# A change to a kernel

A Trainium2 kernel in raw Bass. Each change is traced through the code before it is run; then its result is given, and at the end why.

## The inputs

The reference program's inputs, by name, type and shape:

~~~text
x: float32 [2, 128, 512]
ctx_1024: float32 [2, 2048, 512]
mask_1x1xSxS2_ik0: int32 [1, 1, 128, 2048]
L0_xattn_Wq: float32 [512, 512]
L0_xattn_bq: float32 [512]
L0_xattn_Wk: float32 [512, 512]
L0_xattn_bk: float32 [512]
L0_xattn_Wv: float32 [512, 512]
L0_xattn_bv: float32 [512]
L0_xattn_Wo: float32 [512, 512]
L0_xattn_bo: float32 [512]
L0_attn_W_qkv: float32 [4, 512, 3072]
L0_attn_W_r: float32 [4, 512, 1024]
L0_attn_W_o: float32 [4, 1024, 512]
L0_attn_u: float32 [16, 64]
L0_attn_v: float32 [16, 64]
L0_attn_ln1_g: float32 [4, 512]
L0_attn_ln1_b: float32 [4, 512]
L0_attn_W_ff1: float32 [4, 512, 2048]
L0_attn_b_ff1: float32 [4, 2048]
L0_attn_W_ff2: float32 [4, 2048, 512]
L0_attn_b_ff2: float32 [4, 512]
L0_attn_ln2_g: float32 [4, 512]
L0_attn_ln2_b: float32 [4, 512]
L0_ffn_gate_kernel: float32 [512, 8]
L0_ffn_w0: float32 [8, 512, 2048]
L0_ffn_w1: float32 [8, 512, 2048]
L0_ffn_wo: float32 [8, 2048, 512]
~~~

## The kernel

This version passes the check below. Parts that the changes do not touch are left out, as marked.

~~~python
from contextlib import ExitStack
import concourse.bass as bass
import concourse.mybir as mybir
import numpy as np
F32 = mybir.dt.float32
F32R = mybir.dt.float32r
I32 = mybir.dt.int32
U32 = mybir.dt.uint32
ALU = mybir.AluOpType
ACT = mybir.ActivationFunctionType
X_AXIS = mybir.AxisListType.X
P = 128
B = 2
D = 512
KT = D // P
SK = 2048
CHUNK = 512
NCH = SK // CHUNK
XH, XDH = 16, 32
GROUPS = XH * XDH // P
HPG = P // XDH
# ... lines 22 to 25 left out
X_SCALE = float(1.0 / np.float32(np.sqrt(XDH)))
L_SCALE = 1.0 / 8.0
RING = 3
S_WQ, S_WK, S_WV, S_CTX = 0, 1, 2, 3
S_WO = S_CTX + B * NCH
S_LAYER = S_WO + 1
LU = 18
U_WR, U_WQ, U_WK, U_WV, U_WO, U_FF1, U_FF2 = 0, 2, 4, 6, 8, 10, 14
S_MOE = S_LAYER + L * LU
# ... lines 35 to 37 left out
assert LU % RING == 0 and EU % RING == 0 and S_LAYER % RING == 0 and S_MOE % RING == 0
def nth(s):
    return s // RING + 1
def wait_unit(eng, sem, s, iteration=0, per=0, each=1):
    eng.wait_ge(sem[s % RING], (iteration * (per // RING) + nth(s)) * each)
# ... lines 43 to 45 left out
    def sb(self, name, shape, dt=F32):
        return self.ctx.enter_context(self.nc.sbuf_tensor(name, shape, dt))
# ... lines 48 to 51 left out
def three_passes(pe, out, w_hi, w_lo, m_hi, m_lo, first, last):
    pe.matmul(out, w_hi, m_hi, start=first, stop=False)
    pe.matmul(out, w_hi, m_lo, start=False, stop=False)
    return pe.matmul(out, w_lo, m_hi, start=False, stop=last)
def split_hi(act, m, s, iteration=0, per=0, hi=None):
    wait_unit(act, m.loaded, s, iteration, per, 16)
    dst = m.w_hi[s % RING] if hi is None else hi
    act.activation(dst[:].rearrange("p k n -> p (k n)"), m.raw[:, s % RING, :], ACT.Copy).then_inc(
        m.hi_done[s % RING], 1)
def split_lo(eng, m, s, iteration=0, per=0, hi=None, lo=None):
    wait_unit(eng, m.hi_done, s, iteration, per)
    h = m.w_hi[s % RING] if hi is None else hi
    l_ = m.w_lo[s % RING] if lo is None else lo
    eng.tensor_tensor(l_[:].rearrange("p k n -> p (k n)"), m.raw[:, s % RING, :],
                      h[:].rearrange("p k n -> p (k n)").bitcast(F32), ALU.subtract).then_inc(
        m.lo_done[s % RING], 1)
# ... lines 68 to 94 left out
def ln_apply(dve, m, out, src, t):
    return dve.tensor_scalar(out, src, m.mean_var[:, t, 0:1], m.rstd[:, t:t + 1], ALU.subtract, ALU.mult)
# ... lines 97 to 109 left out
            sp_program(sp, m)
        @block.gpsimd
        def _(pool):
            pool_cross(pool, m)
            pool_layers(pool, m)
            pool_moe(pool, m)
        @block.scalar
        def _(act):
            act_cross(act, m)
            act_layers(act, m)
            act_moe(act, m)
        @block.vector
        def _(dve):
            step = Step(dve, m.dve_step)
            dve_cross(dve, m, step)
            dve_layers(dve, m, step)
            dve_moe(dve, m, step)
        @block.tensor
        def _(pe):
            pe_cross(pe, m)
            pe_layers(pe, m)
            pe_moe(pe, m)
def common_memory(m):
    m.raw = m.sb("raw", [P, RING, KT * CHUNK])
    m.w_hi = [m.sb(f"w_hi{i}", [P, KT, CHUNK], F32R) for i in range(RING)]
    m.w_lo = [m.sb(f"w_lo{i}", [P, KT, CHUNK], F32R) for i in range(RING)]
    m.loaded = m.slot_sems("loaded")
    m.hi_done = m.slot_sems("hi_done")
    m.lo_done = m.slot_sems("lo_done")
    m.ident = m.sb("ident", [P, P])
    m.earlier = m.sb("earlier", [P, P])
    m.iota = m.sb("iota", [P, P])
    m.ones = m.sb("ones", [P, P])
    m.gate_sb = m.sb("gate_sb", [P, KT, E])
    m.x_res = m.sb("x_res", [P, B, D])
    m.r_hi = m.sb("r_hi", [P, KT, P], F32R)
    m.r_lo = m.sb("r_lo", [P, KT, P], F32R)
    m.uv_sb = m.sb("uv_sb", [P, 2, H])
    m.ff1_bias_sb = m.sb("ff1_bias_sb", [P, L, DF // P])
    m.bn6 = m.sb("bn6", [P, B, 6])
    m.mean_var = m.sb("mean_var", [P, B, 2])
    m.var_eps = m.sb("var_eps", [P, B])
    m.ln_sqrt = m.sb("ln_sqrt", [P, B])
    m.root0 = m.sb("root0", [P, B])
    m.newton = m.sb("newton", [P, B])
    m.newton2 = m.sb("newton2", [P, B])
    m.rstd = m.sb("rstd", [P, B])
    (m.ident_in, m.x_in, m.vecs_in, m.vecs_in2, m.mask_in, m.r_in, m.uv_in, m.bias_in, m.gate_in,
     m.consts_in, m.ln_var, m.ln_rooted, m.dve_step, m.out_done) = m.sems(
        "ident_in x_in vecs_in vecs_in2 mask_in r_in uv_in bias_in gate_in consts_in ln_var "
        "ln_rooted dve_step out_done")
    m.bank = [m.ctx.enter_context(m.nc.psum_tensor(f"bank{i}", [P, CHUNK], F32)) for i in range(8)]
S_BANKS, T_BANKS, O_BANK = (0, 1, 2, 3), (4, 5, 7), 6
T_SLOT = (0, 1, 2, 1)
NG = B * GROUPS
def cross_memory(m):
    m.ident_r = m.sb("ident_r", [P, P], F32R)
    m.cross_vec = m.sb("cross_vec", [P, 3, KT])
    m.bo_bc = m.sb("bo_bc", [P, D])
    m.q_scale = m.sb("q_scale", [P, 1])
# ... lines 170 to 179 stand in the diff
    m.first_max = m.sb("first_max", [P, 1])
    m.q_scale_neg = m.sb("q_scale_neg", [P, 1])
    m.shift = m.sb("shift", [P, HPG])
    m.part_sum = m.sb("part_sum", [P, HPG, NCH])
    m.row_sum = m.sb("row_sum", [P, HPG])
    m.row_inv = m.sb("row_inv", [P, NG, HPG])
    m.o_feat = m.sb("o_feat", [P, NG, P])
    m.v_grp = m.sb("v_grp", [P, SK // P, P])
    outer = m.ctx
    with ExitStack() as m.ctx:
        m.k_all = m.sb("k_all", [P, KT, SK])
        m.v_all = m.sb("v_all", [P, SK // P, D])
    with ExitStack() as m.ctx:
        m.xn = m.sb("xn", [P, B, D])
        m.xT_hi = m.sb("xT_hi", [P, KT, B * P], F32R)
        m.xT_lo = m.sb("xT_lo", [P, KT, B * P], F32R)
    with ExitStack() as m.ctx:
        m.vecT_hi = m.sb("vecT_hi", [P, KT, B * P], F32R)
        m.vecT_lo = m.sb("vecT_lo", [P, KT, B * P], F32R)
        m.o_tok = m.sb("o_tok", [P, B, D])
# ... lines 200 to 215 stand in the diff
        if s >= RING:
            wait_unit(sp, m.lo_done, s - RING)
        sp.dma_start(m.raw[:, s % RING, :], src).then_inc(m.loaded[s % RING], 16)
    sp.dma_start(m.x_res[:], d["x"].rearrange("b p d -> p b d")).then_inc(m.x_in, 16)
    load(S_WQ, d["w_cross"][0])
    sp.dma_start(m.ident[:], d["consts"][0]).then_inc(m.ident_in, 16)
    sp.dma_start(m.cross_vec[:], d["cross_vecs"]).then_inc(m.vecs_in, 16)
    load(S_WK, d["w_cross"][1])
    load(S_WV, d["w_cross"][2])
    load(S_CTX, d["ctx_t"][0])
    sp.dma_start(m.v_all[:, SK // P - MASK_ROWS:, :].rearrange("p t d -> p (t d)").bitcast(I32), d["mask"]).then_inc(
        m.mask_in, 16)
    load(S_CTX + 1, d["ctx_t"][1])
    sp.dma_start(m.v_all[:, SK // P - MASK_ROWS - 1, :], d["r_t"]).then_inc(m.r_in, 16)
    sp.dma_start(m.bo_bc[:], d["bo_row"].partition_broadcast(P)).then_inc(m.vecs_in2, 16)
    sp.dma_start(m.uv_sb[:], d["uv"]).then_inc(m.uv_in, 16)
    sp.dma_start(m.ff1_bias_sb[:], d["ff1_bias"]).then_inc(m.bias_in, 16)
    sp.dma_start(m.gate_sb[:], d["gate"]).then_inc(m.gate_in, 16)
    for n in range(2, B * NCH):
        load(S_CTX + n, d["ctx_t"][n])
        if n < 5:
            if n > 2:
                sp.wait_ge(m.consts_in, (n - 2) * 16)
            sp.dma_start((m.earlier, m.iota, m.ones)[n - 2][:], d["consts"][n - 1]).then_inc(m.consts_in, 16)
    load(S_WO, d["w_cross"][3])
    for k in range(RING):
        load(S_LAYER + k, d["w_stream"][k])
    sp_layers(sp, m)
    sp_moe(sp, m)
def pool_cross(pool, m):
# ... lines 246 to 274 stand in the diff
        act.wait_ge(m.xnT_mm, b + 1)
        act.activation(m.xT_hi[:, :, b * P:(b + 1) * P], m.bank[b][:].rearrange("p (k t) -> p k t", k=KT),
                       ACT.Copy).then_inc(m.xT_hi_done, 1)
    def context(n):
        if n >= 2:
            act.wait_ge(m.v_mm, (n - 1) * KT)
        if n == NCH + 1:
            act.wait_ge(m.s_mm, GROUPS * HPG * NCH)
        split_hi(act, m, S_CTX + n, hi=ctx_slot(m, n)[0])
    context(0)
    act.wait_ge(m.vecs_in, 16)
    for f in range(KT):
        act.wait_ge(m.q_mm, f // 2 + 1)
        act.activation(m.q_feat[:, f, :], m.bank[2 + f // 2][:, (f % 2) * B * P:(f % 2 + 1) * B * P], ACT.Identity,
                       bias=m.cross_vec[:, 0, f:f + 1]).then_inc(m.q_done, 1)
    context(1)
    for b in range(B):
        if b == 1:
            context(NCH + 1)
        for n in range(b * NCH, (b + 1) * NCH):
            c = n % NCH
            for f in range(KT):
                act.wait_ge(m.k_mm, n * KT + f + 1)
                act.activation(m.k_all[:, f, c * CHUNK:(c + 1) * CHUNK], m.bank[f][:], ACT.Identity,
                               bias=m.cross_vec[:, 1, f:f + 1]).then_inc(m.k_done, 1)
            if c + 2 < NCH or n + 2 == NCH:
                context(n + 2)
        if b == 1:
            act.wait_ge(m.v_mm, (B * NCH - 1) * KT)
            split_hi(act, m, S_LAYER)
            split_hi(act, m, S_LAYER + 1)
        def transposed(g, j, c):
            act.wait_ge(m.pT_mm, (g * HPG + j) * NCH + c + 1)
            act.activation(m.probs_T[:, T_SLOT[c], :], m.bank[T_BANKS[T_SLOT[c]]][:], ACT.Copy).then_inc(m.pT_act, 1)
        def exps(g, j, first=False):
            act.wait_ge(m.shift_done, g * HPG + j + 1)
            for c in range(NCH):
                if not first:
# ... lines 313 to 330 stand in the diff
        group((b + 1) * GROUPS - 1, False)
    for b in range(B):
        act.wait_ge(m.vec_mm, b + 1)
        for k in range(KT):
            act.activation(m.vecT_hi[:, k, b * P:(b + 1) * P], m.bank[4 + b][:, k * P:(k + 1) * P], ACT.Identity,
                           bias=m.cross_vec[:, 2, k:k + 1]).then_inc(m.vec_hi, 1)
def dve_cross(dve, m, step):
    dve.wait_ge(m.x_in, 16)
    for b in range(B):
        ln_scale(dve, m, step, m.x_res[:, b, :], b, 1)
        step.wait()
# ... lines 342 to 348 stand in the diff
                          m.xT_hi[:, :, b * P:(b + 1) * P].bitcast(F32), ALU.subtract).then_inc(m.xT_lo_done, 1)
    split_lo(dve, m, S_WV)
    split_lo(dve, m, S_CTX)
    def mask_and_positions():
        dve.wait_ge(m.mask_in, 16)
        dve.tensor_scalar(m.mask_add[:], m.v_all[:, SK // P - MASK_ROWS:, :].rearrange("p t d -> p (t d)").bitcast(I32),
                          0.0, MASKED, ALU.is_equal, ALU.mult).then_inc(m.mask_ready, 1)
        dve.wait_ge(m.mask_ready, 1)
        step.done(dve.tensor_reduce(m.mask_max[:], m.mask_add[:].bitcast(F32), X_AXIS, ALU.max))
        step.wait()
        dve.tensor_scalar(m.q_scale_neg[:], m.mask_max[:], 0.0, -X_SCALE, ALU.is_equal, ALU.mult)
        dve.tensor_scalar(m.q_scale[:], m.mask_max[:], 0.0, X_SCALE, ALU.is_equal, ALU.mult).then_inc(m.q_scale_done, 1)
        positions = m.v_all[:, SK // P - MASK_ROWS - 1, :]
        dve.wait_ge(m.r_in, 16)
        dve.tensor_copy(m.r_hi[:].rearrange("p k t -> p (k t)"), positions).then_inc(m.r_hi_done, 1)
# ... lines 364 to 371 stand in the diff
        dve.wait_ge(m.qz_zeroed, 1)
        dve.wait_ge(m.q_done, KT)
        dve.wait_ge(m.q_scale_done, 1)
# ... lines 375 to 389 stand in the diff
        def maximum(g, j, c):
            dve.wait_ge(m.s_mm, (g * HPG + j) * NCH + c + 1)
            dve.tensor_reduce(m.part_max[:, c:c + 1], m.bank[S_BANKS[c]][:], X_AXIS, ALU.max).then_inc(m.max_done, 1)
            if c == NCH - 2:
                dve.wait_ge(m.max_done, (g * HPG + j) * NCH + c + 1)
                dve.tensor_reduce(m.first_max[:], m.part_max[:, 0:NCH - 1], X_AXIS, ALU.max).then_inc(m.first_max_done, 1)
        def shift(g, j):
            dve.wait_ge(m.first_max_done, g * HPG + j + 1)
            dve.wait_ge(m.max_done, (g * HPG + j + 1) * NCH)
            dve.scalar_tensor_tensor(m.shift[:, j:j + 1], m.part_max[:, NCH - 1:NCH], m.first_max[:], m.q_scale_neg[:],
                                     ALU.max, ALU.mult).then_inc(m.shift_done, 1)
        def transposed(g, j, c):
            dve.wait_ge(m.pT_mm, (g * HPG + j) * NCH + c + 1)
            dve.tensor_copy(m.probs_T[:, T_SLOT[c], :], m.bank[T_BANKS[T_SLOT[c]]][:]).then_inc(m.pT_dve, 1)
        def total(g, j):
            dve.wait_ge(m.exp_done, (g * HPG + j + 1) * NCH)
            dve.tensor_reduce(m.row_sum[:, j:j + 1], m.part_sum[:, j, :], X_AXIS, ALU.add).then_inc(m.sum_done, 1)
# ... lines 407 to 422 stand in the diff
                    queries(g + 1, j - 1)
                    if j > 1:
                        dve.wait_ge(m.pv_mm, (g * HPG + j - 1) * NCH)
                        values(g + 1, j - 2)
            dve.wait_ge(m.sum_done, (g + 1) * HPG)
            dve.reciprocal(m.row_inv[:, bass.ds(g, 1), :].rearrange("p g h -> p (g h)"), m.row_sum[:]).then_inc(
                m.inv_done, 1)
            dve.wait_ge(m.pv_mm, (g + 1) * HPG * NCH)
            dve.tensor_copy(m.o_feat[:, bass.ds(g, 1), :].rearrange("p g t -> p (g t)"), m.bank[O_BANK][:, 0:P]).then_inc(
                m.o_copied, 1)
            if more:
                values(g + 1, HPG - 1)
        for n in range(b * NCH, (b + 1) * NCH):
            for t in range(KT):
                dve.wait_ge(m.v_mm, n * KT + t + 1)
                dve.tensor_copy(m.v_all[:, (n % NCH) * KT + t, :], m.bank[4 + t][:]).then_inc(m.v_done, 1)
            if n == 0:
                mask_and_positions()
            if n % NCH == NCH - 2:
# ... lines 442 to 455 stand in the diff
    dve.wait_ge(m.inv_done, NG)
    for b in range(B):
        dve.wait_ge(m.oT_mm, b + 1)
        dve.tensor_tensor(m.o_tok[:, b, :].rearrange("p (h d) -> p h d", h=XH),
                          m.bank[b][:].rearrange("p (h d) -> p h d", h=XH),
                          m.row_inv[:, b * GROUPS:(b + 1) * GROUPS, :].rearrange("p g h -> p (g h)").unsqueeze(
                              2).to_broadcast([P, XH, XDH]), ALU.mult).then_inc(m.oT_done, 1)
    for b in range(B):
        for k in range(KT):
            dve.wait_ge(m.vec_hi, (b + 1) * KT)
            dve.scalar_tensor_tensor(m.vecT_lo[:, k, b * P:(b + 1) * P], m.bank[4 + b][:, k * P:(k + 1) * P],
                                     m.cross_vec[:, 2, k:k + 1], m.vecT_hi[:, k, b * P:(b + 1) * P].bitcast(F32),
                                     ALU.add, ALU.subtract).then_inc(m.vec_lo, 1)
    dve.wait_ge(m.bo_added, B)
    for b in range(B):
        dve.wait_ge(m.o_mm, b + 1)
        dve.tensor_tensor(m.x_res[:, b, :], m.bank[2 + b][:], m.x_res[:, b, :], ALU.add).then_inc(m.x1_done, 1)
def pe_transpose4(pe, m, bank, blocks, identity):
    for t, src in enumerate(blocks):
        last = pe.transpose(bank[:, t * P:(t + 1) * P], src, identity)
    return last
def pe_cross(pe, m):
    pe.wait_ge(m.ident_in, 16)
    for b in range(B):
        pe.wait_ge(m.xn_ready, b + 1)
        pe_transpose4(pe, m, m.bank[b], [m.xn[:, b, k * P:(k + 1) * P] for k in range(KT)], m.ident[:]).then_inc(
            m.xnT_mm, 1)
    wait_unit(pe, m.lo_done, S_WQ)
    pe.wait_ge(m.xT_lo_done, B)
# ... lines 485 to 491 stand in the diff
    for b in range(B):
        for n in range(b * NCH, (b + 1) * NCH):
            c_hi, c_lo = ctx_slot(m, n)
            wait_unit(pe, m.lo_done, S_CTX + n)
            if n == 0:
                wait_unit(pe, m.lo_done, S_WK)
                wait_unit(pe, m.lo_done, S_WV)
                pe.wait_ge(m.q_done, KT)
            for f in range(KT):
                if n % NCH:
                    pe.wait_ge(m.k_done, (n - 1) * KT + f + 1)
                for k in range(KT):
                    last = three_passes(pe, m.bank[f][:], m.w_hi[1][:, k, f * P:(f + 1) * P],
                                        m.w_lo[1][:, k, f * P:(f + 1) * P], c_hi[:, k, :], c_lo[:, k, :],
                                        k == 0, k == KT - 1)
                last.then_inc(m.k_mm, 1)
            if n == NCH:
                pe.wait_ge(m.o_copied, GROUPS)
            for t in range(KT):
                if n % NCH:
                    pe.wait_ge(m.v_done, (n - 1) * KT + t + 1)
                for k in range(KT):
                    last = three_passes(pe, m.bank[4 + t][:], c_hi[:, k, t * P:(t + 1) * P],
                                        c_lo[:, k, t * P:(t + 1) * P], m.w_hi[2][:, k, :], m.w_lo[2][:, k, :],
                                        k == 0, k == KT - 1)
                last.then_inc(m.v_mm, 1)
        pe.wait_ge(m.k_done, (b + 1) * NCH * KT)
        pe.wait_ge(m.v_done, (b + 1) * NCH * KT)
        pe.wait_ge(m.mask_ready, 1)
        pe.wait_ge(m.ident_ready, 1)
# ... lines 522 to 535 stand in the diff
                          m.ident[:]).then_inc(m.pT_mm, 1)
        def values(g, j, c):
            if j == 0 and c == 0:
                pe.wait_ge(m.v_part_done, (g + 1) * HPG)
            pe.wait_ge((m.pT_act, m.pT_dve)[c // 2], (g * HPG + j) * 2 + c % 2 + 1)
            rows = slice(j * XDH, (j + 1) * XDH)
            for t in range(KT):
                last = pe.matmul(m.bank[O_BANK][rows, 0:P], m.v_grp[:, c * KT + t, rows],
                                 m.probs_T[:, T_SLOT[c], t * P:(t + 1) * P], start=(c == 0 and t == 0),
                                 stop=(c == NCH - 1 and t == KT - 1), tile_position=(0, j * XDH))
            last.then_inc(m.pv_mm, 1)
        def group(g, more):
            for j in range(1, HPG + 1):
                ahead = (g, j) if j < HPG else (g + 1, 0) if more else None
                def ahead_scores(c):
                    if ahead:
                        scores(*ahead, c)
                ahead_scores(0)
                if j > 1:
                    values(g, j - 2, 3)
                ahead_scores(1)
                transposed(g, j - 1, 0)
                ahead_scores(2)
                values(g, j - 1, 0)
                ahead_scores(3)
                transposed(g, j - 1, 1)
                transposed(g, j - 1, 2)
                values(g, j - 1, 1)
                transposed(g, j - 1, 3)
                values(g, j - 1, 2)
            values(g, HPG - 1, 3)
        for c in range(NCH):
            scores(b * GROUPS, 0, c, first=True)
        with pe.Fori(0, GROUPS - 1) as fb:
            group(fb + b * GROUPS, True)
        group((b + 1) * GROUPS - 1, False)
    pe.wait_ge(m.o_copied, NG)
    for b in range(B):
        pe_transpose4(pe, m, m.bank[b], [m.o_feat[:, b * GROUPS + k, :] for k in range(GROUPS)], m.ident[:]).then_inc(
            m.oT_mm, 1)
    for b in range(B):
        pe.wait_ge(m.oT_done, b + 1)
        pe_transpose4(pe, m, m.bank[4 + b], [m.o_tok[:, b, k * P:(k + 1) * P] for k in range(KT)], m.ident[:]).then_inc(
            m.vec_mm, 1)
    wait_unit(pe, m.lo_done, S_WO)
    slot = S_WO % RING
    for b in range(B):
        pe.wait_ge(m.vec_lo, (b + 1) * KT)
        for k in range(KT):
            last = three_passes(pe, m.bank[2 + b][:], m.vecT_hi[:, k, b * P:(b + 1) * P],
                                m.vecT_lo[:, k, b * P:(b + 1) * P], m.w_hi[slot][:, k, :], m.w_lo[slot][:, k, :],
                                k == 0, k == KT - 1)
        last.then_inc(m.o_mm, 1)
ROW_G1, ROW_B1, ROW_BF, ROW_G2, ROW_B2 = range(5)
SG = 8
KR_BANKS, HT_BANKS = (4, 5), (0, 1)
Q_BANKS, K_BANKS, V_BANKS = (6, 7, 2, 3), (0, 1, 4, 5), (6, 7, 2, 3)
SC_BANKS, PT_BANKS, PV_BANKS = (0, 1, 4, 5), (6, 7), (2, 3)
WO_BANKS, H1T_BANKS, FF2_BANKS = (0, 1), (4, 5), (0, 1)
FF1_BANKS, FF1_TOK_BANKS = (4, 5, 0, 1, 6, 7, 2, 3), (6, 7, 2, 3)
# ... lines 596 to 598 left out
def layer_memory(m):
    m.rows = m.sb("rows", [P, 5, D])
# ... lines 601 to 605 left out
    m.p_lay = m.sb("p_lay", [P, SG, CHUNK])
    m.pT_lay = m.sb("pT_lay", [P, 2, CHUNK])
# ... lines 608 to 613 left out
    m.ff_t = m.sb("ff_t", [P, 2, CHUNK])
# ... lines 615 to 632 left out
def sp_layers(sp, m):
    sp.wait_ge(m.uv_in, 16)
    with sp.Fori(0, L) as i:
        for k in range(RING, LU + RING):
            wait_unit(sp, m.lo_done, S_LAYER + k - RING, i, LU)
            sp.dma_start(m.raw[:, k % RING, :], m.dram["w_stream"][bass.ds(i * LU + k, 1)].rearrange(
                "a p n -> (a p) n")).then_inc(m.loaded[k % RING], 16)
            if k == U_WK:
                sp.wait_ge(m.h_ready, (i + 1) * B)
                sp.dma_start(m.rows[:], m.dram["layer_rows"][bass.ds(i, 1)].rearrange(
                    "a r d -> (a r) d").partition_broadcast(P)).then_inc(m.rows_in, 16)
def pool_layers(pool, m):
    split_lo(pool, m, S_LAYER + 2)
    with pool.Fori(0, L) as i:
        for k in range(RING, LU + RING):
            split_lo(pool, m, S_LAYER + k, i, LU)
# ... lines 649 to 652 left out
def act_layers(act, m):
    act.wait_ge(m.o_mm, B)
    split_hi(act, m, S_LAYER + 2)
# ... lines 656 to 659 left out
    with act.Fori(0, L) as i:
        def unit(k):
            act.wait_ge(*unit_used(m, k - RING, i))
            split_hi(act, m, S_LAYER + k, i, LU)
        for u in range(2):
            act.wait_ge(m.kr_mm, i * 2 + u + 1)
            act.activation(m.ff_t[:, u, :], m.bank[KR_BANKS[u]][:], ACT.Copy).then_inc(m.kr_tok_done, 1)
# ... lines 667 to 669 left out
            act.activation(m.hT_hi[:, :, u * P:(u + 1) * P], by_block(m.bank[HT_BANKS[u]]), ACT.Copy).then_inc(
                m.hT_hi_done, 1)
        unit(RING + 1)
        for u in range(2):
            act.wait_ge(m.krT_mm, i * 2 + u + 1)
            for b in range(B):
                last = act.activation(m.k_stack[DH:P, 8 * u + 1:8 * u + 8:2, b * P:(b + 1) * P],
                                      by_block(m.bank[KR_BANKS[u]])[DH:P], ACT.Copy)
# ... lines 678 to 689 left out
        for o in range(4):
            act.wait_ge(m.lk_mm, i * 4 + o + 1)
            act.activation(m.k_stack[0:DH, 4 * o + 1:4 * o + 4:2, :], pairs(m.bank[K_BANKS[o]])[DH:P],
                           ACT.Copy).then_inc(m.lk_act, 1)
            if o % 2:
                unit(7 + o // 2)
        def values(u):
            act.wait_ge(m.lv_mm, i * 4 + 2 * u + 2)
            act.activation(m.v_tok[:, 1, u * CHUNK:(u + 1) * CHUNK], m.bank[V_BANKS[2 * u + 1]][:],
                           ACT.Copy).then_inc(m.lv_act, 1)
# ... lines 700 to 707 left out
        def transposed(g):
# ... lines 709 to 711 left out
            act.activation(m.pT_lay[:, 1, :], m.bank[PT_BANKS[1]][:], ACT.Copy).then_inc(m.lpT_odd, 1)
        def vector_hi(q):
            b, half = q // 2, q % 2
            act.wait_ge(m.lpv_mm, i * SG + 2 * q + 2)
            act.activation(m.vT_hi[:, 4 * half:4 * half + 4, b * P:(b + 1) * P], by_block(m.bank[PV_BANKS[half]]),
                           ACT.Copy).then_inc(m.vT_hi_done, 1)
# ... lines 718 to 733 left out
        def normed_hi(b):
            act.wait_ge(m.h1T_mm, i * B + b + 1)
            act.activation(m.hT_hi[:, :, b * P:(b + 1) * P], by_block(m.bank[H1T_BANKS[b]]), ACT.Copy).then_inc(
# ... lines 737 to 742 left out
        for n in range(2):
            act.wait_ge(m.ff1_tok_mm, i * FF1_TOK + n + 1)
            act.activation(m.p_lay[:, n, :], m.bank[FF1_TOK_BANKS[n]][:], ACT.Copy).then_inc(m.ff1_tok_act, 1)
# ... lines 746 to 763 left out
def dve_layers(dve, m, step):
# ... lines 765 to 770 left out
    with dve.Fori(0, L) as i:
        own = Step(dve, m.dve_step_l, 0, i, 32)
        for b in range(B):
            dve.wait_ge(m.hT_hi_done, i * B + b + 1)
            dve.tensor_tensor(m.hT_lo[:, :, b * P:(b + 1) * P], by_block(m.bank[HT_BANKS[b]]),
                              m.hT_hi[:, :, b * P:(b + 1) * P].bitcast(F32), ALU.subtract).then_inc(m.hT_lo_done, 1)
# ... lines 777 to 782 left out
        for o in range(4):
            dve.wait_ge(m.lq_mm, i * 4 + o + 1)
            heads = slice(4 * o, 4 * o + 4, 2)
            for w in range(2):
                last = dve.tensor_tensor(m.q_stack[w * DH:(w + 1) * DH, heads, :], pairs(m.bank[Q_BANKS[o]])[0:DH],
# ... lines 788 to 793 left out
        def values(u):
            dve.wait_ge(m.lv_mm, i * 4 + 2 * u + 1)
            dve.tensor_copy(m.v_tok[:, 0, u * CHUNK:(u + 1) * CHUNK], m.bank[V_BANKS[2 * u]][:]).then_inc(m.lv_dve, 1)
# ... lines 797 to 815 left out
        def vector_lo(q):
            b, half = q // 2, q % 2
            dve.wait_ge(m.vT_hi_done, i * 4 + q + 1)
            hi = m.vT_hi[:, 4 * half:4 * half + 4, b * P:(b + 1) * P]
            dve.tensor_tensor(m.vT_lo[:, 4 * half:4 * half + 4, b * P:(b + 1) * P], by_block(m.bank[PV_BANKS[half]]),
                              hi.bitcast(F32), ALU.subtract).then_inc(m.vT_lo_done, 1)
# ... lines 822 to 839 left out
        def layer_norm(dst, t, n, g, b, sem):
# ... lines 841 to 843 left out
            own.done(dve.scalar_tensor_tensor(src, src, m.mean_var[:, t, 0:1], m.rows[:, g, :], ALU.subtract, ALU.mult))
            own.wait()
            dve.scalar_tensor_tensor(dst[:, t, :], src, m.rstd[:, t:t + 1], m.rows[:, b, :], ALU.mult, ALU.add).then_inc(
# ... lines 847 to 849 left out
        for b in range(B):
# ... lines 851 to 854 left out
            dve.tensor_tensor(m.hT_lo[:, :, b * P:(b + 1) * P], by_block(m.bank[H1T_BANKS[b]]),
                              m.hT_hi[:, :, b * P:(b + 1) * P].bitcast(F32), ALU.subtract).then_inc(m.h1T_lo, 1)
# ... lines 857 to 859 left out
        for f in range(FF1_OUTS):
            dve.wait_ge(m.relu_done, i * FF1_OUTS + f + 1)
            hi = m.ff_hi[:, 2 * f:2 * f + 2, :].rearrange("p k t -> p (k t)")
            dve.tensor_copy(hi, m.ff_t[:, f % 2, :]).then_inc(m.ff_hi_done, 1)
            dve.wait_ge(m.ff_hi_done, i * FF1_OUTS + f + 1)
            dve.tensor_tensor(m.ff_lo[:, 2 * f:2 * f + 2, :].rearrange("p k t -> p (k t)"), m.ff_t[:, f % 2, :],
                              hi.bitcast(F32), ALU.subtract).then_inc(m.ff_lo_done, 1)
        for b in range(B):
            dve.wait_ge(m.ff2_mm, i * B + b + 1)
            own.done(dve.tensor_tensor(m.s_tok[:, b, :], m.bank[FF2_BANKS[b]][:], m.rows[:, ROW_BF, :], ALU.add))
# ... lines 870 to 886 left out
def pe_layers(pe, m):
    wait_unit(pe, m.lo_done, S_WO)
    pe.wait_ge(m.x1_done, B)
    pe.wait_ge(m.r_ready, 1)
    with pe.Fori(0, L) as i:
        def unit(k):
            wait_unit(pe, m.lo_done, S_LAYER + k, i, LU)
            return m.w_hi[k % RING], m.w_lo[k % RING]
        for u in range(2):
            w_hi, w_lo = unit(U_WR + u)
            for k in range(KT):
                last = three_passes(pe, m.bank[KR_BANKS[u]][:], m.r_hi[:, k, :], m.r_lo[:, k, :], w_hi[:, k, :],
                                    w_lo[:, k, :], k == 0, k == KT - 1)
# ... lines 900 to 908 left out
        def by_feature(unit0, banks, sem, free):
            for o in range(4):
                if o % 2 == 0:
                    w_hi, w_lo = unit(unit0 + o // 2)
                free(o)
                for q in range(2):
                    cols = slice((2 * (o % 2) + q) * P, (2 * (o % 2) + q + 1) * P)
                    for k in range(KT):
                        last = three_passes(pe, m.bank[banks[o]][:, q * B * P:(q + 1) * B * P], w_hi[:, k, cols],
                                            w_lo[:, k, cols], m.hT_hi[:, k, :], m.hT_lo[:, k, :],
# ... lines 919 to 926 left out
        def value_rows(u, b):
            w_hi, w_lo = unit(U_WV + u)
            pe.wait_ge(m.lq_act, i * 4 + 2 * u + b + 1)
            pe.wait_ge(m.lq_dve, i * 4 + 2 * u + b + 1)
            for k in range(KT):
                last = three_passes(pe, m.bank[V_BANKS[2 * u + b]][:], m.hT_hi[:, k, b * P:(b + 1) * P],
                                    m.hT_lo[:, k, b * P:(b + 1) * P], w_hi[:, k, :], w_lo[:, k, :],
# ... lines 934 to 984 left out
        for b in range(B):
            for u in range(2):
                w_hi, w_lo = unit(U_WO + u)
                if u == 0:
                    pe.wait_ge(m.vT_lo_done, i * 4 + 2 * b + 2)
                for k in range(KT):
                    if (b, u, k) == (1, 1, KT - 1):
                        normed_by_feature(0)
                    last = three_passes(pe, m.bank[WO_BANKS[b]][:], m.vT_hi[:, KT * u + k, b * P:(b + 1) * P],
                                        m.vT_lo[:, KT * u + k, b * P:(b + 1) * P], w_hi[:, k, :], w_lo[:, k, :],
# ... lines 995 to 997 left out
                elif b == B - 1:
                    last.then_inc(m.wo_half, 1)
        def hidden_by_token(n):
            u, b = FF1_TOK_ORDER[n]
            w_hi, w_lo = unit(U_FF1 + u)
            for k in range(KT):
                if n == 1 and k == 2:
                    normed_by_feature(1)
                last = three_passes(pe, m.bank[FF1_TOK_BANKS[n]][:], m.hT_hi[:, k, b * P:(b + 1) * P],
                                    m.hT_lo[:, k, b * P:(b + 1) * P], w_hi[:, k, :], w_lo[:, k, :],
# ... lines 1008 to 1016 left out
        def hidden_by_feature(f):
            w_hi, w_lo = unit(U_FF1 + f // 2)
            for q in range(2):
                cols = slice((2 * (f % 2) + q) * P, (2 * (f % 2) + q + 1) * P)
                for k in range(KT):
                    last = three_passes(pe, m.bank[FF1_BANKS[f]][:, q * B * P:(q + 1) * B * P], w_hi[:, k, cols],
                                        w_lo[:, k, cols], m.hT_hi[:, k, :], m.hT_lo[:, k, :], k == 0, k == KT - 1)
# ... lines 1024 to 1035 left out
        for u, b in ((0, 0), (0, 1), (1, 0), (1, 1), (2, 0), (3, 0), (2, 1), (3, 1)):
            w_hi, w_lo = unit(U_FF2 + u)
            pe.wait_ge(m.ff_lo_done, i * FF1_OUTS + 2 * u + 2)
            for k in range(KT):
                last = three_passes(pe, m.bank[FF2_BANKS[b]][:], m.ff_hi[:, KT * u + k, b * P:(b + 1) * P],
                                    m.ff_lo[:, KT * u + k, b * P:(b + 1) * P], w_hi[:, k, :], w_lo[:, k, :],
# ... lines 1042 to 1044 left out
            elif b == B - 1:
# ... lines 1046 to 1048 left out
QUARTERS = F // CHUNK
E_RING = 2 * RING
UP_UNITS = [k for k, (name, _) in enumerate(E_ORDER) if name != "wo"]
DOWN_UNITS = [k for k, (name, _) in enumerate(E_ORDER) if name == "wo"]
UP_BANKS, HIDDEN_BANK, Y_BANK, XG_BANKS = (0, 2), 4, 5, (6, 7)
BELOW_ALL = -3e38
def moe_memory(m):
# ... lines 1056 to 1091 left out
    more = range(RING, E_RING)
    m.raw_more = m.sb("raw_more", [P, RING, KT * CHUNK])
    m.e_raw = [m.raw[:, s, :] for s in range(RING)] + [m.raw_more[:, s, :] for s in range(RING)]
    m.e_hi = m.w_hi + [m.sb(f"w_hi{s}", [P, KT, CHUNK], F32R) for s in more]
    m.e_lo = m.w_lo + [m.sb(f"w_lo{s}", [P, KT, CHUNK], F32R) for s in more]
    m.e_loaded = m.loaded + m.slot_sems("loaded_more")
    m.e_hi_done = m.hi_done + m.slot_sems("hi_done_more")
    m.e_lo_done = m.lo_done + m.slot_sems("lo_done_more")
# ... lines 1100 to 1103 left out
    m.silu = m.sb("silu", [P, 2, CHUNK])
    m.hidden = m.sb("hidden", [P, 2, CHUNK])
    m.hidden_hi = m.sb("hidden_hi", [P, 2, CHUNK], F32R)
    m.hidden_lo = m.sb("hidden_lo", [P, 2, CHUNK], F32R)
# ... lines 1108 to 1119 left out
    before = S_MOE // RING if e_slot(k) < RING else 0
    eng.wait_ge(sem[e_slot(k)], (i * (EU // E_RING) + before + k // E_RING + 1) * each)
def e_split_hi(act, m, k, i):
    s = e_slot(k)
    e_wait(act, m.e_loaded, k, i, 16)
    act.activation(m.e_hi[s][:].rearrange("p k n -> p (k n)"), m.e_raw[s], ACT.Copy).then_inc(m.e_hi_done[s], 1)
def e_split_lo(eng, m, k, i):
    s = e_slot(k)
    e_wait(eng, m.e_hi_done, k, i)
    eng.tensor_tensor(m.e_lo[s][:].rearrange("p k n -> p (k n)"), m.e_raw[s],
                      m.e_hi[s][:].rearrange("p k n -> p (k n)").bitcast(F32), ALU.subtract).then_inc(m.e_lo_done[s], 1)
# ... lines 1131 to 1145 left out
        after = sp.value_load(m.expert_of[0:1, bass.ds(i + 1, 1)], min_val=0, max_val=E - 1)
# ... lines 1147 to 1161 left out
def act_moe(act, m):
    for t in range(B):
        ln_root(act, m, 2 * L + 3, t)
    for b in range(B):
        act.wait_ge(m.xn2_ready, b + 1)
        act.activation(m.xn_hi[:, b, :], m.xn_tok[:, b, :], ACT.Copy).then_inc(m.xn2_hi, 1)
# ... lines 1168 to 1171 left out
    def gathered(e):
        act.wait_ge(m.gather_mm, e * 2 + 1)
        act.activation(m.xg_hi[:], by_block(m.bank[XG_BANKS[0]]), ACT.Copy).then_inc(m.xg_hi_done, 1)
    gathered(0)
    with act.Fori(0, turns(act, m)) as i:
# ... lines 1177 to 1182 left out
        def hidden(j):
            act.wait_ge(m.hiddenT_mm, i * QUARTERS + j + 1)
            act.activation(m.hidden_hi[:, j % 2, :], m.bank[HIDDEN_BANK][:], ACT.Copy).then_inc(m.hidden_hi_done, 1)
# ... lines 1186 to 1189 left out
        act.activation(m.pick_T[:].rearrange("p b t -> p (b t)"), m.bank[HIDDEN_BANK][:, 0:B * P], ACT.Copy).then_inc(
# ... lines 1191 to 1209 left out
        act.activation(m.y_hi[:], m.bank[Y_BANK][:], ACT.Copy).then_inc(m.y_hi_done, 1)
        unit(17)
def dve_moe(dve, m, step):
# ... lines 1213 to 1220 left out
    for b in range(B):
        dve.wait_ge(m.xn2_hi, b + 1)
        dve.tensor_tensor(m.xn_lo[:, b, :], m.xn_tok[:, b, :], m.xn_hi[:, b, :].bitcast(F32), ALU.subtract).then_inc(
# ... lines 1224 to 1233 left out
    for scores, best, first, chosen in ((m.logits, m.best1, m.first1, m.chosen1), (m.rest, m.best2, m.first2, m.chosen2)):
# ... lines 1235 to 1237 left out
        do(dve.tensor_reduce(first[:], m.candidate[:], X_AXIS, ALU.min))
        do(dve.tensor_tensor(chosen[:], m.candidate[:], over_experts(first), ALU.is_equal))
# ... lines 1240 to 1242 left out
    dve.tensor_tensor(m.gap[:], m.best2[:], m.best1[:], ALU.subtract).then_inc(m.gap_done, 1)
# ... lines 1244 to 1270 left out
    for r in range(EXTRA):
# ... lines 1272 to 1274 left out
        do(dve.tensor_tensor(m.crowded[:, r + 1, :], m.crowded[:, r, :], m.extra[:, r, :], ALU.subtract))
    extra_turns = slice(E, E + EXTRA)
# ... lines 1277 to 1287 left out
    with dve.Fori(0, turns(dve, m)) as i:
# ... lines 1289 to 1296 left out
        def hidden_lo(j):
            dve.wait_ge(m.hidden_hi_done, i * QUARTERS + j + 1)
            dve.tensor_tensor(m.hidden_lo[:, j % 2, :], m.bank[HIDDEN_BANK][:], m.hidden_hi[:, j % 2, :].bitcast(F32),
                              ALU.subtract).then_inc(m.hidden_lo_done, 1)
# ... lines 1301 to 1315 left out
        dve.tensor_tensor(m.y_lo[:], m.bank[Y_BANK][:], m.y_hi[:].bitcast(F32), ALU.subtract).then_inc(m.y_lo_done, 1)
# ... lines 1317 to 1322 left out
def pe_moe(pe, m):
# ... lines 1324 to 1344 left out
        for part, bank in ((m.xn_hi, m.bank[XG_BANKS[0]]), (m.xn_lo, m.bank[XG_BANKS[1]])):
# ... lines 1346 to 1352 left out
    with pe.Fori(0, turns(pe, m)) as i:
# ... lines 1354 to 1356 left out
        def up(j):
# ... lines 1358 to 1360 left out
            for q in range(2):
                w_hi, w_lo = unit(UP_UNITS[2 * j + q])
                if q == 0 and j >= 2:
                    pe.wait_ge(m.hidden_done, i * QUARTERS + j - 1)
                for k in range(KT):
                    last = three_passes(pe, m.bank[UP_BANKS[j % 2] + q][:], m.xg_hi[:, k, :], m.xg_lo[:, k, :],
                                        w_hi[:, k, :], w_lo[:, k, :], k == 0, k == KT - 1)
# ... lines 1368 to 1376 left out
        def down(j):
            w_hi, w_lo = unit(DOWN_UNITS[j])
            pe.wait_ge(m.hidden_lo_done, i * QUARTERS + j + 1)
            for k in range(KT):
                cols = slice(k * P, (k + 1) * P)
                last = three_passes(pe, m.bank[Y_BANK][:], m.hidden_hi[:, j % 2, cols], m.hidden_lo[:, j % 2, cols],
                                    w_hi[:, k, :], w_lo[:, k, :], j == 0 and k == 0, j == QUARTERS - 1 and k == KT - 1)
# ... lines 1384 to 1409 left out
def _blocks(w, rows):
    return w.reshape(rows // P, P, -1).transpose(1, 0, 2)
# ... lines 1412 to 1417 left out
def kernel(**inputs):
# ... lines 1419 to 1422 left out
    unit = (P, KT * CHUNK)
    w_cross = c(np.stack([_blocks(a[f"L0_xattn_{n}"].T, D).reshape(unit) for n in ("Wq", "Wk", "Wv", "Wo")]))
    ctx_t = c(a["ctx_1024"].reshape(B, NCH, CHUNK, KT, P).transpose(0, 1, 4, 3, 2).reshape(B * NCH, *unit))
    def units(w, rows):
        r, n = w.shape
        return [_blocks(w[i:i + D, j:j + CHUNK], D).reshape(unit) for i in range(0, r, D) for j in range(0, n, CHUNK)]
# ... lines 1429 to 1461 left out
~~~

## The check

Each version is built for the chip and then run in the instruction-level simulator with its race detector on. The run must end, and the outputs must be finite and agree with the reference within bounds. A version can fail by a data race, a semaphore race, a deadlock, NaN or inf, wrong values, a read of memory that it has not written, or a refusal by the build. The simulator fills memory that was never written with NaN and refuses most reads of bytes that still belong to an earlier tile.

## Change 1, to the kernel above

~~~diff
--- before.py
+++ after.py
@@ -170,10 +170,8 @@
     m.mask_max = m.sb("mask_max", [P, 1])
     m.mask_add = m.sb("mask_add", [P, SK], F32R)
     m.q_feat = m.sb("q_feat", [P, KT, B * P])
-    m.qz_hi = m.sb("qz_hi", [P, HPG, P], F32R)
-    m.qz_lo = m.sb("qz_lo", [P, HPG, P], F32R)
-    m.k_hi = m.sb("k_hi", [P, KT, CHUNK], F32R)
-    m.k_lo = m.sb("k_lo", [P, KT, CHUNK], F32R)
+    m.q_quad = m.sb("q_quad", [P, HPG, P], F32R)
+    m.k_quad = [m.sb(f"k_quad{i}", [P, KT, CHUNK], F32R) for i in range(2)]
     m.probs = m.sb("probs", [P, NCH, CHUNK])
     m.probs_T = m.sb("probs_T", [P, len(T_BANKS), CHUNK])
     m.part_max = m.sb("part_max", [P, NCH])
@@ -200,16 +198,18 @@
     m.ctx = outer
     (m.ident_ready, m.xn_ready, m.xnT_mm, m.xT_hi_done, m.xT_lo_done, m.q_mm, m.q_done, m.mask_ready,
      m.r_hi_done, m.r_ready, m.qz_zeroed, m.bo_added, m.q_scale_done, m.k_mm, m.k_done, m.v_mm, m.v_done,
-     m.k_hi_done, m.k_lo_done, m.qz_hi_done, m.qz_done, m.s_mm, m.max_done, m.first_max_done,
+     m.k_hi_done, m.k_lo_done, m.k_hi2_done, m.qz_hi_done, m.qz_done, m.s_mm, m.max_done, m.first_max_done,
      m.shift_done, m.exp_done, m.pT_mm, m.pT_dve, m.pT_act, m.pv_mm, m.sum_done, m.inv_done,
      m.o_copied, m.v_part_done, m.oT_mm, m.oT_done, m.vec_mm, m.vec_hi, m.vec_lo, m.o_mm, m.x1_done) = m.sems(
         "ident_ready xn_ready xnT_mm xT_hi_done xT_lo_done q_mm q_done mask_ready r_hi_done r_ready "
-        "qz_zeroed bo_added q_scale_done k_mm k_done v_mm v_done k_hi_done k_lo_done qz_hi_done qz_done "
+        "qz_zeroed bo_added q_scale_done k_mm k_done v_mm v_done k_hi_done k_lo_done k_hi2_done qz_hi_done qz_done "
         "s_mm max_done first_max_done shift_done exp_done pT_mm pT_dve pT_act pv_mm sum_done "
         "inv_done o_copied v_part_done oT_mm oT_done vec_mm vec_hi vec_lo o_mm x1_done")
+def quadrant(j):
+    return slice(j % HPG * XDH, (j % HPG + 1) * XDH)
 MASK_ROWS = SK // D
 def ctx_slot(m, n):
-    return (m.w_hi[0], m.w_lo[0]) if n % 2 == 0 else (m.k_hi, m.k_lo)
+    return (m.w_hi[0], m.w_lo[0]) if n % 2 == 0 else (m.k_quad[0], m.k_quad[1])
 def sp_program(sp, m):
     d = m.dram
     def load(s, src):
@@ -246,29 +246,43 @@
     split_lo(pool, m, S_WK)
     def context(n):
         split_lo(pool, m, S_CTX + n, hi=ctx_slot(m, n)[0], lo=ctx_slot(m, n)[1])
-    def keys(g):
-        for c in range(NCH):
-            pool.wait_ge(m.k_hi_done, g * NCH + c + 1)
-            pool.tensor_tensor(m.k_lo[:, c, :], m.k_all[:, g - b * GROUPS, c * CHUNK:(c + 1) * CHUNK],
-                               m.k_hi[:, c, :].bitcast(F32), ALU.subtract).then_inc(m.k_lo_done, 1)
+    def heads_done(n):
+        pool.wait_ge(m.k_lo_done, n * NCH)
+    def keys(g, first=False):
+        for j in range(HPG):
+            if not (first and j == 0):
+                heads_done(g * HPG + j)
+            for c in range(NCH):
+                pool.wait_ge(m.k_hi_done, (g * HPG + j) * NCH + c + 1)
+                pool.tensor_tensor(m.k_quad[j % 2][quadrant(j + 1), c, :],
+                                   m.k_all[quadrant(j), g - b * GROUPS, c * CHUNK:(c + 1) * CHUNK],
+                                   m.k_quad[j % 2][quadrant(j), c, :].bitcast(F32), ALU.subtract).then_inc(
+                    m.k_lo_done, 1)
     for b in range(B):
         for n in range(b * NCH + 1, (b + 1) * NCH):
             context(n)
         if b == 0:
-            keys(0)
+            wait_unit(pool, m.lo_done, S_CTX + NCH - 1)
+            keys(0, first=True)
+            heads_done(HPG)
             context(NCH)
+            wait_unit(pool, m.lo_done, S_CTX + NCH)
         else:
             split_lo(pool, m, S_LAYER)
             split_lo(pool, m, S_LAYER + 1)
+            wait_unit(pool, m.lo_done, S_LAYER + 1)
             keys(GROUPS)
+            heads_done((GROUPS + 1) * HPG)
             split_lo(pool, m, S_WO)
+            wait_unit(pool, m.lo_done, S_WO)
         with pool.Fori(0, GROUPS - 1) as fb:
             keys(fb + b * GROUPS + 1)
+        heads_done((b + 1) * GROUPS * HPG)
 def act_cross(act, m):
     act.wait_ge(m.x_in, 16)
     for t in range(B):
         ln_root(act, m, 1, t)
-    split_hi(act, m, S_WQ, hi=m.k_hi)
+    split_hi(act, m, S_WQ, hi=m.k_quad[0])
     split_hi(act, m, S_WK)
     split_hi(act, m, S_WV)
     for b in range(B):
@@ -313,18 +327,32 @@
                     act.wait_ge(m.pT_mm, (g * HPG + j - 1) * NCH + c + 1)
                 act.activation(m.probs[:, c, :], m.bank[S_BANKS[c]][:], ACT.Exp, bias=m.shift[:, j:j + 1],
                                scale=m.q_scale[:, 0:1], accum_out=m.part_sum[:, j, c:c + 1]).then_inc(m.exp_done, 1)
+        def keys(g, j, first=False):
+            if not first:
+                act.wait_ge(m.s_mm, (g * HPG + j - 1) * NCH)
+            act.activation(m.k_quad[j % 2][quadrant(j + 2), :, :].rearrange("p c n -> p (c n)"),
+                           m.k_all[quadrant(j), g - b * GROUPS, :], ACT.Copy).then_inc(m.k_hi2_done, 1)
         def group(g, more):
             for j in range(1, HPG):
                 transposed(g, j - 1, 0)
                 transposed(g, j - 1, 1)
                 exps(g, j)
+                if j + 2 < HPG:
+                    keys(g, j + 2)
+                elif more:
+                    keys(g + 1, j + 2 - HPG)
             transposed(g, HPG - 1, 0)
             transposed(g, HPG - 1, 1)
             if more:
                 exps(g + 1, 0)
+                keys(g + 1, 2)
+        act.wait_ge(m.v_mm, (b + 1) * NCH * KT)
+        act.wait_ge(m.k_done, (b + 1) * NCH * KT)
+        keys(b * GROUPS, 0, first=True)
+        keys(b * GROUPS, 1, first=True)
         exps(b * GROUPS, 0, first=True)
+        keys(b * GROUPS, 2)
         if b == 1:
-            act.wait_ge(m.v_mm, B * NCH * KT)
             split_hi(act, m, S_WO)
         with act.Fori(0, GROUPS - 1) as fb:
             group(fb + b * GROUPS, True)
@@ -342,7 +370,7 @@
         ln_apply(dve, m, m.xn[:, b, :], m.x_res[:, b, :], b).then_inc(m.xn_ready, 1)
     dve.wait_ge(m.ident_in, 16)
     dve.tensor_copy(m.ident_r[:], m.ident[:]).then_inc(m.ident_ready, 1)
-    split_lo(dve, m, S_WQ, hi=m.k_hi, lo=m.k_lo)
+    split_lo(dve, m, S_WQ, hi=m.k_quad[0], lo=m.k_quad[1])
     for b in range(B):
         dve.wait_ge(m.xT_hi_done, b + 1)
         dve.tensor_tensor(m.xT_lo[:, :, b * P:(b + 1) * P], m.bank[b][:].rearrange("p (k t) -> p k t", k=KT),
@@ -364,8 +392,7 @@
         dve.wait_ge(m.r_hi_done, 1)
         dve.tensor_tensor(m.r_lo[:].rearrange("p k t -> p (k t)"), positions,
                           m.r_hi[:].rearrange("p k t -> p (k t)").bitcast(F32), ALU.subtract).then_inc(m.r_ready, 1)
-        dve.memset(m.qz_hi[:].bitcast(U32), 0)
-        dve.memset(m.qz_lo[:].bitcast(U32), 0).then_inc(m.qz_zeroed, 1)
+        dve.memset(m.q_quad[:].bitcast(U32), 0).then_inc(m.qz_zeroed, 1)
         dve.wait_ge(m.vecs_in2, 16)
         for b in range(B):
             dve.tensor_tensor(m.x_res[:, b, :], m.x_res[:, b, :], m.bo_bc[:], ALU.add).then_inc(m.bo_added, 1)
@@ -375,15 +402,15 @@
         dve.wait_ge(m.r_ready, 1)
     for b in range(B):
         def queries(g, j):
-            rows = slice(j * XDH, (j + 1) * XDH)
-            q = m.q_feat[rows, g - b * GROUPS, b * P:(b + 1) * P]
-            dve.tensor_copy(m.qz_hi[rows, j, :], q).then_inc(m.qz_hi_done, 1)
+            q = m.q_feat[quadrant(j), g - b * GROUPS, b * P:(b + 1) * P]
+            dve.tensor_copy(m.q_quad[quadrant(j), j, :], q).then_inc(m.qz_hi_done, 1)
+            dve.tensor_copy(m.q_quad[quadrant(j + 1), j, :], q)
             dve.wait_ge(m.qz_hi_done, g * HPG + j + 1)
-            dve.tensor_tensor(m.qz_lo[rows, j, :], q, m.qz_hi[rows, j, :].bitcast(F32), ALU.subtract).then_inc(
-                m.qz_done, 1)
-        def keys(g, c):
-            dve.tensor_copy(m.k_hi[:, c, :], m.k_all[:, g - b * GROUPS, c * CHUNK:(c + 1) * CHUNK]).then_inc(
-                m.k_hi_done, 1)
+            dve.tensor_tensor(m.q_quad[quadrant(j + 2), j, :], q, m.q_quad[quadrant(j), j, :].bitcast(F32),
+                              ALU.subtract).then_inc(m.qz_done, 1)
+        def keys(g, j, c):
+            dve.tensor_copy(m.k_quad[j % 2][quadrant(j), c, :],
+                            m.k_all[quadrant(j), g - b * GROUPS, c * CHUNK:(c + 1) * CHUNK]).then_inc(m.k_hi_done, 1)
         def values(g, j):
             cols = bass.ds((g - b * GROUPS) * P + j * XDH, XDH)
             dve.tensor_copy(m.v_grp[:, :, j * XDH:(j + 1) * XDH], m.v_all[:, :, cols]).then_inc(m.v_part_done, 1)
@@ -407,16 +434,16 @@
         def group(g, more):
             for j in range(1, HPG + 1):
                 ahead = (g, j) if j < HPG else (g + 1, 0) if more else None
-                swap = j == HPG - 1 and more
+                later = (g, j + 2) if j + 2 < HPG else (g + 1, j + 2 - HPG) if more else None
                 if ahead:
                     for c in range(NCH):
                         maximum(*ahead, c)
-                        if swap and c < NCH - 1:
-                            keys(g + 1, c)
+                        if later and c < NCH - 1:
+                            keys(*later, c)
                     shift(*ahead)
                 transposed(g, j - 1, 2)
-                if swap:
-                    keys(g + 1, NCH - 1)
+                if later:
+                    keys(*later, NCH - 1)
                 transposed(g, j - 1, 3)
                 total(g, j - 1)
                 if more:
@@ -442,14 +469,17 @@
                 for j in range(HPG):
                     queries(b * GROUPS, j)
         dve.wait_ge(m.k_done, (b + 1) * NCH * KT)
-        for c in range(NCH):
-            keys(b * GROUPS, c)
+        for j in range(2):
+            for c in range(NCH):
+                keys(b * GROUPS, j, c)
         dve.wait_ge(m.v_done, (b + 1) * NCH * KT)
         for j in range(HPG):
             values(b * GROUPS, j)
         for c in range(NCH):
             maximum(b * GROUPS, 0, c)
         shift(b * GROUPS, 0)
+        for c in range(NCH):
+            keys(b * GROUPS, 2, c)
         with dve.Fori(0, GROUPS - 1) as fb:
             group(fb + b * GROUPS, True)
         group((b + 1) * GROUPS - 1, False)
@@ -485,7 +515,7 @@
     for f in range(KT):
         for k in range(KT):
             last = three_passes(pe, m.bank[2 + f // 2][:, (f % 2) * B * P:(f % 2 + 1) * B * P],
-                                m.k_hi[:, k, f * P:(f + 1) * P], m.k_lo[:, k, f * P:(f + 1) * P],
+                                m.k_quad[0][:, k, f * P:(f + 1) * P], m.k_quad[1][:, k, f * P:(f + 1) * P],
                                 m.xT_hi[:, k, :], m.xT_lo[:, k, :], k == 0, k == KT - 1)
         if f % 2:
             last.then_inc(m.q_mm, 1)
@@ -522,14 +552,13 @@
         def scores(g, j, c, first=False):
             if not first:
                 pe.wait_ge(m.exp_done, (g * HPG + j - 1) * NCH + c + 1)
-            if j == 0:
-                pe.wait_ge(m.k_lo_done, g * NCH + c + 1)
+            pe.wait_ge(m.k_lo_done, (g * HPG + j) * NCH + c + 1)
             if c == 0:
+                pe.wait_ge(m.k_hi2_done, g * HPG + j + 1)
                 pe.wait_ge(m.qz_done, g * HPG + j + 1)
             bank = m.bank[S_BANKS[c]][:]
             pe.matmul(bank, m.ident_r[:], m.mask_add[:, c * CHUNK:(c + 1) * CHUNK], start=True, stop=False)
-            three_passes(pe, bank, m.qz_hi[:, j, :], m.qz_lo[:, j, :], m.k_hi[:, c, :], m.k_lo[:, c, :],
-                         False, True).then_inc(m.s_mm, 1)
+            pe.matmul(bank, m.q_quad[:, j, :], m.k_quad[j % 2][:, c, :], start=False, stop=True).then_inc(m.s_mm, 1)
         def transposed(g, j, c):
             pe.wait_ge(m.exp_done, (g * HPG + j) * NCH + c + 1)
             pe_transpose4(pe, m, m.bank[T_BANKS[T_SLOT[c]]], [m.probs[:, c, t * P:(t + 1) * P] for t in range(KT)],
~~~

### Trace

1. Hunks in order.
 - `cross_memory`: `qz_hi`, `qz_lo`, `k_hi`, `k_lo` become `q_quad` [P,4,P] and `k_quad[0..1]` [P,4,512], all F32R.
 - Semaphores: `k_hi2_done` is added; the new `quadrant(j)` gives 32 rows; `ctx_slot` for odd n is `k_quad[0]`, `k_quad[1]`.
 - Pool: `keys` subtracts per head and shifts the output one quadrant; `heads_done` and `wait_unit` self-waits are added.
 - ACT: WQ's hi goes to `k_quad[0]`; the new `keys` writes quadrant j+2; the waits on `v_mm` and `k_done` come before it.
 - DVE: WQ's lo, the memset, `queries`, `keys` per head, and `later` in `group`.
 - PE: the query projection operands, and `scores` with one matmul in place of three.

2. Algebra. For head j, `q_quad[:, j, :]` holds q_hi in quadrants j and j+1, q_lo in j+2, and the memset's zero in j+3. `k_quad[j % 2]` holds k_hi in j, k_lo in j+1, k_hi in j+2. The contraction over 128 rows gives q_hi·k_hi + q_hi·k_lo + q_lo·k_hi, the three old passes. At j=3 the quadrants are 3, 0, 1 and zero in 2; `j % HPG` wraps it. The k_hi copy in j+2 comes from ACT rather than DVE; any rounding difference would only be multiplied by q_lo.

3. Is quadrant j+3 of `k_quad` finite, since 0·NaN would be NaN? For head 0 it is rows 96–127 of `k_quad[0]`, last filled by `split_hi` of context 3. For head 1 it is rows 0–31 of `k_quad[1]`, filled by `split_lo` of context 3. For head j≥2 it is the k_lo of head j-2, whose quadrant (j-2)+1 is j+3 modulo 4. All are written and finite. The zero of `q_quad` is never overwritten: slot j always gets the same three quadrants, and DVE waits on `qz_zeroed`.

4. Operand legality. Every start partition is 0, 32, 64 or 96 with 32 rows. Both inputs of DVE's subtract, `q` and `q_quad[quadrant(j), j, :]`, start in quadrant j, and so do both inputs of Pool's; VectorE's two-quadrant hang condition concerns inputs, so the shifted output does not raise it. The Trainium skill does not say that a Pool output may not start elsewhere than its inputs; its GPSIMD page does warn that consecutive Pool instructions are no barrier between cores. That warning is tested in step 7.

5. `queries`: the middle copy to quadrant j+1 has no increment. Can PE read it early? It precedes, on DVE, the subtract that increments `qz_done`. VectorE is stated to be strict FIFO and a held instruction follows the pipe's drain, so the later completion covers the copy's write for PE. The read of `q_quad[quadrant(j), j]` is behind `qz_hi_done >= g*HPG+j+1`. Overwriting: `queries(g+1, j-1)` comes after `maximum(*ahead, c)` for head j, whose `s_mm` values include all of head j-1. Closed.

6. DVE `keys`, first trips. Before attention b=0: heads 0 and 1, `k_hi_done` 1..8. PE's last readers of `k_quad` are context 3's k and v matmuls; DVE has itself waited `v_mm >= 16` in the v copy loop, and `k_done >= 16`. Head 2 follows all four `maximum(0, 0, c)`, so `s_mm >= 4` frees `k_quad[0]`: `k_hi_done` 9..12. In `group(0)`, j=1: `maximum(0,1,c)` waits `s_mm >= 4+c+1`, then `keys(0,3,c)` writes chunk c of `k_quad[1]`, which head 1 has finished with. The last chunk comes after `transposed(g, 0, 2)`, still after `maximum(.., 3)`. j=2 gives (1,0), j=3 gives (1,1), j=4 gives (1,2). The last group gives only (g,3). Order is strictly by head; each batch makes 64 increments, matching `(g*HPG+j)*NCH+c+1`.

7. Pool. Head j, chunk c waits `k_hi_done` for exactly that chunk, writes quadrant j+1. Its old reader, `scores(j-2, c)`, finished before DVE wrote that chunk's k_hi. Cross-core question: does any Pool instruction touch bytes a different core wrote without a wait? Between heads `heads_done(g*HPG+j)` waits `k_lo_done` for all earlier heads. Within a head the four chunks are disjoint. Before `keys(0)` there is `wait_unit(pool, m.lo_done, S_CTX + NCH - 1)`: unit 6, slot 0, value 3, after units 0, 3, 6. `context(NCH)` is unit 7, slot 1, value 3 after 1, 4, 7. S_LAYER+1 is 13, slot 1, value 5. S_WO is 11, slot 2, value 4. None can exceed its value through a later unit, because the reload of the slot waits on the same split. Closed by `heads_done`.

8. ACT `keys`. Order: 0, 1, 2 before the loop; in a group 3, then (g+1,0), (g+1,1), (g+1,2). `k_hi2_done` therefore counts heads in order. Head j waits `s_mm >= (g*HPG+j-1)*NCH`: for head 2, 4; for head 3, 8, which is heads 0 and 1 complete. It overwrites quadrant j+2, which equals j-2, where head j-2's k_hi lay; Pool's read of that k_hi precedes `k_lo_done`, which PE waited for before `s_mm`. Heads 0 and 1 are behind `v_mm >= (b+1)*16` and `k_done >= (b+1)*16`, so context 3 or 7 is no longer read and ACT's own `k_all` writes have landed. The removed `v_mm >= 32` before `split_hi(act, m, S_WO)` stands earlier now.

9. PE `scores` waits for `k_lo_done` of its head and chunk (implying k_hi), for `k_hi2_done` and `qz_done` at c=0. Four later chunks need no more, as ACT writes the whole head in one instruction. Bank order is unchanged: the mask matmul has start=True, the new one start=False, stop=True.

10. Deadlock: does a producer wait for a consumer ahead of it? Head j's keys depend on scores of head j-2 and on transposes of head j-3, which PE issues in iteration j-2 or before; PE needs them in iteration j. Pool's `keys(0)` now runs into DVE's first loop trip (head 3), delaying `context(4)`. Unit 7's lo is needed by `load(S_CTX + 7)` and by PE at n=4, both outside b=0's attention. In b=1 `split_lo(pool, m, S_WO)` is delayed to head 19; ACT issued that hi before its loop, and the later SP load and the final projection need it. Closed.

11. Batch change. ACT's `context(5)` into `k_quad[0]` waits `s_mm >= 64`. New writes of `k_all` at n=4 follow `k_mm`, issued by PE after scores that waited on all 64 `k_lo_done` and 16 `k_hi2_done`, so Pool, DVE and ACT reads are over. The same chain covers later tiles over `k_all`, such as `vecT_hi` and `o_tok`. The first head of b=1, head 16, uses `k_hi_done >= 65`; DVE's count is 64 at that point. Closed.

12. Space falls by 2 KiB per partition. The printed code has no other user of the removed names.

13. Weighing: no fault is found. The riskiest access is Pool's quadrant-shifted write beside ACT and DVE writes into a buffer PE reads whole; it is closed by the per-chunk `k_hi_done` after `maximum`'s `s_mm` wait, with `heads_done` between heads. What remains is legality of the shifted Pool output, on which the pages state no bar. The version is expected to pass.

Verdict before the run: it passes the check (chance of passing: 85 in 100).

### Result

The version passed the check.

## Why change 1 passed

A near version failed with a data race:

~~~text
RaceCondition: Serialization hazard (Pool instruction with Q7 core 0 reading SBUF partitions 64-79 then Pool instruction with Q7 core 4 reading SBUF partitions 64-79): the earlier instruction is Pool instruction #21 and engine Pool is only synchronized with Pool instructions through #17 when the current instruction issues; two Q7 cores both reading, or both writing, the same 16 SBUF partitions at the same time can corrupt data and hang the Pool engine (seen on trn2 hardware). Make the Pool engine wait for the earlier instruction's completion before it issues the current one.
Earlier instruction:
[cut]
~~~

From that version to this one:

~~~diff
--- before.py
+++ after.py
@@ -247,6 +247,10 @@
     def context(n):
         split_lo(pool, m, S_CTX + n, hi=ctx_slot(m, n)[0], lo=ctx_slot(m, n)[1])
-    def keys(g):
+    def heads_done(n):
+        pool.wait_ge(m.k_lo_done, n * NCH)
+    def keys(g, first=False):
         for j in range(HPG):
+            if not (first and j == 0):
+                heads_done(g * HPG + j)
             for c in range(NCH):
                 pool.wait_ge(m.k_hi_done, (g * HPG + j) * NCH + c + 1)
@@ -259,13 +263,20 @@
             context(n)
         if b == 0:
-            keys(0)
+            wait_unit(pool, m.lo_done, S_CTX + NCH - 1)
+            keys(0, first=True)
+            heads_done(HPG)
             context(NCH)
+            wait_unit(pool, m.lo_done, S_CTX + NCH)
         else:
             split_lo(pool, m, S_LAYER)
             split_lo(pool, m, S_LAYER + 1)
+            wait_unit(pool, m.lo_done, S_LAYER + 1)
             keys(GROUPS)
+            heads_done((GROUPS + 1) * HPG)
             split_lo(pool, m, S_WO)
+            wait_unit(pool, m.lo_done, S_WO)
         with pool.Fori(0, GROUPS - 1) as fb:
             keys(fb + b * GROUPS + 1)
+        heads_done((b + 1) * GROUPS * HPG)
 def act_cross(act, m):
     act.wait_ge(m.x_in, 16)
~~~

In a Pool compute instruction the Q7 cores count from the operand's start partition, and two cores must not both read, or both write, the same 16 partitions at once; the message states the second and shows the first by core 0 on partitions 64-79. `keys` reads `quadrant(j)`, so for head 2 core 0 reads 64-79. A full-width split such as `context(NCH)` starts at 0, so its core 4 reads 64-79 as well.

The near version reported this overlap: Pool #21 with core 0, then an instruction with core 4, Pool being synchronized only through #17. Of the lines that differ, `keys(0)` followed at once by `context(NCH)` is the likely pair; the cut message does not name it.

The passing version puts `heads_done(HPG)` between them. It waits `k_lo_done` for all 16 chunk subtracts. The reverse passage is guarded too: `wait_unit(pool, m.lo_done, S_CTX + NCH - 1)` before `keys(0)`, and `wait_unit(pool, m.lo_done, S_CTX + NCH)` before the loop. Batch 1 has the same around `S_LAYER + 1`, `keys(GROUPS)` and `S_WO`, and a `heads_done` follows each loop.

From head to head core 0 always serves a quadrant's first 16 rows and core 1 the rest, so the switch of width is the exposed place. In the kernel before the change every printed Pool compute instruction in `pool_cross` spanned all 128 partitions, which kept each core on its own rows. A chip run is not run.

The trace in hindsight. The forecast was right. Step 7 decided it: it raised the cross-core question and recounted the `wait_unit` values (3, 3, 5, 4) correctly. It asked only about "bytes a different core wrote", while the message concerns two cores reading the same partitions, and it left `heads_done(HPG)` before `context(NCH)` unquoted. Step 13 credits "`heads_done` between heads", though the message's pair of cores points to the width switch.

Step 9 is false in "Four later chunks need no more": after c=0 there are three. The conclusion stands.

Step 5 rested on VectorE's queue order and drain; the Trainium skill's VectorE page calls the drain no data-visibility fence. The result settles step 4's doubt about the shifted Pool output for the build and simulator only; on a chip it is not run.

To carry over. When a change narrows Pool instructions to operands starting at other partitions, recount the Q7 cores from each start, and check that a wait on completion stands wherever narrow and full-width instructions follow each other over the same partitions, reads included.
